# Plan change: batch 0's context addition, FFN layer norm and transposes move from after the attention of batch 3 into its late steps, with an added wait on the Pool engine

A Trainium2 kernel in raw Bass, reviewed for correctness before it was run.

## The reference

~~~python
import numpy as np
import jax
import jax.numpy as jnp
def _softmax(x, axis=-1):
    return jax.nn.softmax(x, axis=axis)
def _gelu(x):
    return jax.nn.gelu(x, approximate=True)
def _silu(x):
    return jax.nn.silu(x)
def _sigmoid(x):
    return jax.nn.sigmoid(x)
def _layernorm(x, axis=-1, eps=1e-05):
    m = jnp.mean(x, axis=axis, keepdims=True)
    v = jnp.var(x, axis=axis, keepdims=True)
    return (x - m) / jnp.sqrt(v + eps)
def _scatter_add(tgt, idx, src, axis=0):
    return tgt.at[idx].add(src)
def _segment_sum(src, seg, n):
    return jax.ops.segment_sum(src, seg, n)
kernel_name = 'mk_decoder_preln_d1_seqx_r4_db1b48'
def setup_inputs(seed: int=0):
    np.random.seed(seed)
    _w = jnp.asarray
    def _rec_inputs():
        import jax
        import jax.numpy as jnp
        _rk = jax.random.key(seed)
        x = 6.313e-05 + 0.9998 * jax.random.normal(jax.random.fold_in(_rk, 1), (4, 1024, 256), jnp.float32)
        _lenS = 1024 - jax.random.randint(jax.random.fold_in(_rk, 7), (4,), 0, max(1, 1024 // 4) + 1, jnp.int32)
        _lenS2 = 77 - jax.random.randint(jax.random.fold_in(_rk, 8), (4,), 0, max(1, 77 // 4) + 1, jnp.int32)
        _ctx_1024P = jax.random.normal(jax.random.fold_in(_rk, 11), (4, 16, 256), jnp.float32)
        _ctx_1024c = jax.random.dirichlet(jax.random.fold_in(_rk, 511), 0.3 * jnp.ones((16,), jnp.float32), (4, 77))
        _ctx_1024t = jnp.einsum('bsk,bkd->bsd', _ctx_1024c, _ctx_1024P)
        _ctx_1024t = _ctx_1024t * jax.lax.rsqrt(jnp.mean(jnp.square(_ctx_1024t)) + 1e-12) * 0.953939
        ctx_1024 = -0.000214406 + 1.00034 * (_ctx_1024t + 0.3 * jax.random.normal(jax.random.fold_in(_rk, 611), (4, 77, 256), jnp.float32))
        return (x, ctx_1024)
    x, ctx_1024 = _rec_inputs()
    def _L0_attn_setup():
        import jax, jax.numpy as jnp
        import numpy as np
        EPS = 1e-05
        NUM_HEADS = 16
        FEATURE_DIM = 16
        CHUNK = 64
        def _phi(x):
            f = x.shape[-1]
            return (x[..., :, None] * x[..., None, :]).reshape(*x.shape[:-1], f * f)
        key = jax.random.key(seed)
        ks = jax.random.split(key, 5)
        b, l, d = (4, 512, 256)
        h, f = (NUM_HEADS, FEATURE_DIM)
        hd = d // h
        scale = 0.02
        return {'hidden_states': jax.random.normal(ks[0], (b, l, d), jnp.float32), 'Wq': jax.random.normal(ks[1], (d, h * f), jnp.float32) * scale, 'Wk': jax.random.normal(ks[2], (d, h * f), jnp.float32) * scale, 'Wv': jax.random.normal(ks[3], (d, h * hd), jnp.float32) * scale, 'Wo': jax.random.normal(ks[4], (h * hd, d), jnp.float32) * scale}
    _L0_attn_all = _L0_attn_setup()
    _L0_attn_in = {k: v for k, v in _L0_attn_all.items() if k in ('Wq', 'Wk', 'Wv', 'Wo')}
    del _L0_attn_all
    def _L0_xattn_setup():
        import jax, jax.numpy as jnp
        import numpy as np
        from jax import lax
        BIG = jnp.float32(1e+30)
        def _pairwise_euclidean(a, b):
            aa = jnp.sum(a * a, axis=-1)[:, None]
            bb = jnp.sum(b * b, axis=-1)[None, :]
            ab = a @ b.T
            return jnp.sqrt(jnp.maximum(aa + bb - 2.0 * ab, 0.0))
        def _dtw_cost(D):
            row0 = jnp.cumsum(D[0])
            def row_step(prev_row, d_row):
                first = d_row[0] + prev_row[0]
                def col_step(left, inp):
                    d_ij, up, diag = inp
                    r = d_ij + jnp.minimum(jnp.minimum(up, left), diag)
                    return (r, r)
                _, rest = lax.scan(col_step, first, (d_row[1:], prev_row[1:], prev_row[:-1]))
                row = jnp.concatenate([first[None], rest])
                return (row, row)
            _, rows = lax.scan(row_step, row0, D[1:])
            return jnp.concatenate([row0[None], rows], axis=0)
        def _backtrack(R, T1, T2):
            L = T1 + T2 - 1
            def step(carry, _):
                i, j, done = carry
                valid = jnp.logical_not(done)
                cd = jnp.where((i > 0) & (j > 0), R[jnp.maximum(i - 1, 0), jnp.maximum(j - 1, 0)], BIG)
                cu = jnp.where(i > 0, R[jnp.maximum(i - 1, 0), j], BIG)
                cl = jnp.where(j > 0, R[i, jnp.maximum(j - 1, 0)], BIG)
                choice = jnp.argmin(jnp.stack([cd, cu, cl]))
                ni = jnp.where(choice <= 1, i - 1, i)
                nj = jnp.where((choice == 0) | (choice == 2), j - 1, j)
                at_origin = (i == 0) & (j == 0)
                ni = jnp.where(at_origin, 0, ni)
                nj = jnp.where(at_origin, 0, nj)
                return ((ni, nj, done | at_origin), (i, j, valid))
            init = (jnp.int32(T1 - 1), jnp.int32(T2 - 1), jnp.bool_(False))
            _, (i_idx, j_idx, valid) = lax.scan(step, init, None, length=L)
            return (i_idx, j_idx, valid)
        def _align_one(small, large):
            T_small, d = small.shape
            T_large = large.shape[0]
            D = _pairwise_euclidean(small, large)
            R = _dtw_cost(D)
            i_idx, j_idx, valid = _backtrack(R, T_small, T_large)
            contrib = small[i_idx] * valid[:, None].astype(small.dtype)
            expanded = jnp.zeros((T_large, d), dtype=small.dtype).at[j_idx].add(contrib)
            return expanded
        key = jax.random.key(seed)
        k1, k2 = jax.random.split(key)
        teacher = jax.random.normal(k1, (16, 100, 256), dtype=jnp.float32)
        student = jax.random.normal(k2, (16, 150, 256), dtype=jnp.float32)
        return {'teacher_features': teacher, 'student_features': student}
    _L0_xattn_all = _L0_xattn_setup()
    _L0_xattn_in = {k: v for k, v in _L0_xattn_all.items() if k in ()}
    del _L0_xattn_all
    def _L0_ffn_setup():
        import jax, jax.numpy as jnp
        import numpy as np
        D_MODEL = 256
        EXPANSION = 4
        D_HIDDEN = D_MODEL * EXPANSION
        NUM_STAGES = int(np.log2(D_HIDDEN))
        def butterfly(y, weights, dim):
            lead = y.shape[:-1]
            for stage in range(weights.shape[0]):
                s = 2 ** stage
                nb = dim // (2 * s)
                yr = y.reshape(*lead, nb, 2, s)
                a = yr[..., 0, :]
                b = yr[..., 1, :]
                w = weights[stage].reshape(nb, s, 2, 2)
                na = w[..., 0, 0] * a + w[..., 0, 1] * b
                nb2 = w[..., 1, 0] * a + w[..., 1, 1] * b
                y = jnp.stack([na, nb2], axis=-2).reshape(*lead, dim)
            return y
        key = jax.random.key(seed)
        ks = jax.random.split(key, 6)
        B, S = (4, 512)
        x = jax.random.normal(ks[0], (B, S, D_MODEL), jnp.float32)
        W_exp = jax.random.normal(ks[1], (D_MODEL, D_HIDDEN), jnp.float32) * 0.02
        b_exp = jnp.zeros((D_HIDDEN,), jnp.float32)
        up_weights = jax.random.normal(ks[2], (NUM_STAGES, D_HIDDEN // 2, 2, 2), jnp.float32) * 0.02
        up_bias = jnp.zeros((D_HIDDEN,), jnp.float32)
        down_weights = jax.random.normal(ks[3], (NUM_STAGES, D_HIDDEN // 2, 2, 2), jnp.float32) * 0.02
        W_con = jax.random.normal(ks[4], (D_HIDDEN, D_MODEL), jnp.float32) * 0.02
        b_con = jnp.zeros((D_MODEL,), jnp.float32)
        down_bias = jnp.zeros((D_MODEL,), jnp.float32)
        return dict(x=x, W_exp=W_exp, b_exp=b_exp, up_weights=up_weights, up_bias=up_bias, down_weights=down_weights, W_con=W_con, b_con=b_con, down_bias=down_bias)
    _L0_ffn_all = _L0_ffn_setup()
    _L0_ffn_in = {k: v for k, v in _L0_ffn_all.items() if k in ('W_exp', 'b_exp', 'up_weights', 'up_bias', 'down_weights', 'W_con', 'b_con', 'down_bias')}
    del _L0_ffn_all
    return {'x': x, 'ctx_1024': ctx_1024, 'L0_attn_Wq': _L0_attn_in['Wq'], 'L0_attn_Wk': _L0_attn_in['Wk'], 'L0_attn_Wv': _L0_attn_in['Wv'], 'L0_attn_Wo': _L0_attn_in['Wo'], 'L0_ffn_W_exp': _L0_ffn_in['W_exp'], 'L0_ffn_b_exp': _L0_ffn_in['b_exp'], 'L0_ffn_up_weights': _L0_ffn_in['up_weights'], 'L0_ffn_up_bias': _L0_ffn_in['up_bias'], 'L0_ffn_down_weights': _L0_ffn_in['down_weights'], 'L0_ffn_W_con': _L0_ffn_in['W_con'], 'L0_ffn_b_con': _L0_ffn_in['b_con'], 'L0_ffn_down_bias': _L0_ffn_in['down_bias']}
def reference(x, ctx_1024, L0_attn_Wq, L0_attn_Wk, L0_attn_Wv, L0_attn_Wo, L0_ffn_W_exp, L0_ffn_b_exp, L0_ffn_up_weights, L0_ffn_up_bias, L0_ffn_down_weights, L0_ffn_W_con, L0_ffn_b_con, L0_ffn_down_bias):
    import jax
    import jax.numpy as jnp
    def _L0_attn_ref(hidden_states, Wq, Wk, Wv, Wo):
        import jax, jax.numpy as jnp
        import numpy as np
        EPS = 1e-05
        NUM_HEADS = 16
        FEATURE_DIM = 16
        CHUNK = 64
        def _phi(x):
            f = x.shape[-1]
            return (x[..., :, None] * x[..., None, :]).reshape(*x.shape[:-1], f * f)
        b, l, d = hidden_states.shape
        h, f = (NUM_HEADS, FEATURE_DIM)
        hd = d // h
        q = (hidden_states @ Wq).reshape(b, l, h, f).transpose(0, 2, 1, 3)
        k = (hidden_states @ Wk).reshape(b, l, h, f).transpose(0, 2, 1, 3)
        v = (hidden_states @ Wv).reshape(b, l, h, hd).transpose(0, 2, 1, 3)
        q = q * f ** (-0.5)
        n = l // CHUNK
        qc = q.reshape(b, h, n, CHUNK, f)
        kc = k.reshape(b, h, n, CHUNK, f)
        vc = v.reshape(b, h, n, CHUNK, hd)
        phi_q = _phi(qc)
        phi_k = _phi(kc)
        mask = jnp.tril(jnp.ones((CHUNK, CHUNK), dtype=q.dtype))
        def step(carry, inp):
            S, z = carry
            pq, pk, qi, ki, vi = inp
            inter_o = jnp.einsum('bhcf,bhfd->bhcd', pq, S)
            inter_z = jnp.einsum('bhcf,bhf->bhc', pq, z)
            A = jnp.einsum('bhcf,bhsf->bhcs', qi, ki) ** 2 * mask
            intra_o = jnp.einsum('bhcs,bhsd->bhcd', A, vi)
            intra_z = A.sum(-1)
            o = (inter_o + intra_o) / (inter_z + intra_z + EPS)[..., None]
            S = S + jnp.einsum('bhcf,bhcd->bhfd', pk, vi)
            z = z + pk.sum(2)
            return ((S, z), o)
        f2 = f * f
        S0 = jnp.zeros((b, h, f2, hd), q.dtype)
        z0 = jnp.zeros((b, h, f2), q.dtype)
        xs = (jnp.moveaxis(phi_q, 2, 0), jnp.moveaxis(phi_k, 2, 0), jnp.moveaxis(qc, 2, 0), jnp.moveaxis(kc, 2, 0), jnp.moveaxis(vc, 2, 0))
        _, o = jax.lax.scan(step, (S0, z0), xs)
        o = jnp.moveaxis(o, 0, 2).reshape(b, h, l, hd)
        o = o.transpose(0, 2, 1, 3).reshape(b, l, h * hd)
        return o @ Wo
    def _L0_xattn_ref(teacher_features, student_features):
        import jax, jax.numpy as jnp
        import numpy as np
        from jax import lax
        BIG = jnp.float32(1e+30)
        def _pairwise_euclidean(a, b):
            aa = jnp.sum(a * a, axis=-1)[:, None]
            bb = jnp.sum(b * b, axis=-1)[None, :]
            ab = a @ b.T
            return jnp.sqrt(jnp.maximum(aa + bb - 2.0 * ab, 0.0))
        def _dtw_cost(D):
            row0 = jnp.cumsum(D[0])
            def row_step(prev_row, d_row):
                first = d_row[0] + prev_row[0]
                def col_step(left, inp):
                    d_ij, up, diag = inp
                    r = d_ij + jnp.minimum(jnp.minimum(up, left), diag)
                    return (r, r)
                _, rest = lax.scan(col_step, first, (d_row[1:], prev_row[1:], prev_row[:-1]))
                row = jnp.concatenate([first[None], rest])
                return (row, row)
            _, rows = lax.scan(row_step, row0, D[1:])
            return jnp.concatenate([row0[None], rows], axis=0)
        def _backtrack(R, T1, T2):
            L = T1 + T2 - 1
            def step(carry, _):
                i, j, done = carry
                valid = jnp.logical_not(done)
                cd = jnp.where((i > 0) & (j > 0), R[jnp.maximum(i - 1, 0), jnp.maximum(j - 1, 0)], BIG)
                cu = jnp.where(i > 0, R[jnp.maximum(i - 1, 0), j], BIG)
                cl = jnp.where(j > 0, R[i, jnp.maximum(j - 1, 0)], BIG)
                choice = jnp.argmin(jnp.stack([cd, cu, cl]))
                ni = jnp.where(choice <= 1, i - 1, i)
                nj = jnp.where((choice == 0) | (choice == 2), j - 1, j)
                at_origin = (i == 0) & (j == 0)
                ni = jnp.where(at_origin, 0, ni)
                nj = jnp.where(at_origin, 0, nj)
                return ((ni, nj, done | at_origin), (i, j, valid))
            init = (jnp.int32(T1 - 1), jnp.int32(T2 - 1), jnp.bool_(False))
            _, (i_idx, j_idx, valid) = lax.scan(step, init, None, length=L)
            return (i_idx, j_idx, valid)
        def _align_one(small, large):
            T_small, d = small.shape
            T_large = large.shape[0]
            D = _pairwise_euclidean(small, large)
            R = _dtw_cost(D)
            i_idx, j_idx, valid = _backtrack(R, T_small, T_large)
            contrib = small[i_idx] * valid[:, None].astype(small.dtype)
            expanded = jnp.zeros((T_large, d), dtype=small.dtype).at[j_idx].add(contrib)
            return expanded
        return jax.vmap(_align_one)(teacher_features, student_features)
    def _L0_ffn_ref(x, W_exp, b_exp, up_weights, up_bias, down_weights, W_con, b_con, down_bias):
        import jax, jax.numpy as jnp
        import numpy as np
        D_MODEL = 256
        EXPANSION = 4
        D_HIDDEN = D_MODEL * EXPANSION
        NUM_STAGES = int(np.log2(D_HIDDEN))
        def butterfly(y, weights, dim):
            lead = y.shape[:-1]
            for stage in range(weights.shape[0]):
                s = 2 ** stage
                nb = dim // (2 * s)
                yr = y.reshape(*lead, nb, 2, s)
                a = yr[..., 0, :]
                b = yr[..., 1, :]
                w = weights[stage].reshape(nb, s, 2, 2)
                na = w[..., 0, 0] * a + w[..., 0, 1] * b
                nb2 = w[..., 1, 0] * a + w[..., 1, 1] * b
                y = jnp.stack([na, nb2], axis=-2).reshape(*lead, dim)
            return y
        h = jnp.einsum('bsd,dh->bsh', x, W_exp) + b_exp
        h = butterfly(h, up_weights, D_HIDDEN)
        h = jax.nn.gelu(h + up_bias, approximate=False)
        h = butterfly(h, down_weights, D_HIDDEN)
        y = jnp.einsum('bsh,hd->bsd', h, W_con) + b_con
        return y + down_bias
    x = x + _L0_attn_ref(_layernorm(x, axis=-1), L0_attn_Wq, L0_attn_Wk, L0_attn_Wv, L0_attn_Wo)
    x = x + _L0_xattn_ref(ctx_1024, _layernorm(x, axis=-1))
    x = x + _L0_ffn_ref(_layernorm(x, axis=-1), L0_ffn_W_exp, L0_ffn_b_exp, L0_ffn_up_weights, L0_ffn_up_bias, L0_ffn_down_weights, L0_ffn_W_con, L0_ffn_b_con, L0_ffn_down_bias)
    return x
_drawn_inputs = setup_inputs
def setup_inputs(seed=0):
    import zlib
    import numpy as np
    out = dict(_drawn_inputs(seed))
    spreads = {'L0_ffn_b_exp': (0.0, 0.1),
     'L0_ffn_up_bias': (0.0, 0.1),
     'L0_ffn_b_con': (0.0, 0.1),
     'L0_ffn_down_bias': (0.0, 0.1)}
    factors = {'L0_attn_Wq': 7.132, 'L0_attn_Wk': 6.892, 'L0_attn_Wv': 5.319, 'L0_attn_Wo': 5.216}
    for name, (base, spread) in spreads.items():
        noise = np.random.default_rng([zlib.crc32(name.encode()), seed]).standard_normal(out[name].shape)
        drawn = base * np.exp(spread * noise) if base else spread * noise
        out[name] = jnp.asarray(drawn.astype(out[name].dtype))
    for name, factor in factors.items():
        out[name] = (out[name] * factor).astype(out[name].dtype)
    return out
~~~

## The kernel before

This version passed the check below.

Parts that the change does not touch are left out, as marked.

~~~python
from contextlib import ExitStack
import concourse.bass as bass
from concourse import mybir
F32 = mybir.dt.float32
BF16 = mybir.dt.bfloat16
ALU = mybir.AluOpType
ACT = mybir.ActivationFunctionType
AX = mybir.AxisListType
P = 128
B, L, D = 4, 1024, 256
NH, HD = 16, 16
S = 77
HID = 1024
KD = D // P
TT = L // P
HALF = 512
HT = HID // P
NG = 4
GH = NH // NG
LEAD, LAST = 5, 8
PARTS = 3
Q_PART = [0, 0, 0, 1, 1, 2]
K_PART = [0, 1, 2, 0, 1, 0]
STACK = len(Q_PART) * HD
LN_EPS, Z_EPS = 1e-5, 1e-5
UPPER, LOWER = 39, 38
W_BLK, CB, EDGE = 26, 40, 8
MID, WIDE = W_BLK // 2, CB - EDGE
T = UPPER + W_BLK - 1
FINAL = UPPER - 2
SPAN = 64 + LOWER
BIG = 1e30
N_STAGE, LOW = 10, 7
DC = D + 1
CH, GRP, RING, HOLD = 8, 8, 16, 32
PAIR, WAYS, LANES = 2, 2, 128
A_PAIRS = 5
FILL = 32 * T * CB // P
def attention_steps():
    return [(g, qc, kt) for g in range(NG) for qc in range(L // HALF) for kt in range((qc + 1) * HALF // P)]
def norm_units(kind, b, gap=0):
    pause, all_tiles = [("pause",)] * gap, (kind, b, 0, TT)
    return ([("stats", kind, b, i) for i in range(TT // 2)] + [("variance",) + all_tiles] + pause + [("root",) + all_tiles] + pause
            + [("rstd",) + all_tiles] + [("normal", kind, b, i) for i in range(TT // 2)])
def half_norm(kind, turn, b, h, add, end):
    tiles = (kind, b, TT // 2 * h, TT // 2 * (h + 1))
    i, j = 2 * h, 2 * h + 1
    return (add + [("stats", kind, b, i), ("stats", kind, b, j), ("variance",) + tiles, ("root",) + tiles, ("rstd",) + tiles,
                   ("normal", kind, b, i), ("normal", kind, b, j), (turn, b, i), (turn, b, j)] + end)
def half_norms(kind, turn, b, adds, first=0):
    def part(h):
        tiles = (kind, b, TT // 2 * h, TT // 2 * (h + 1))
        i, j = 2 * h, 2 * h + 1
        return ([("stats", kind, b, i), ("stats", kind, b, j), ("variance",) + tiles, ("root",) + tiles],
                [("rstd",) + tiles, ("normal", kind, b, i), ("normal", kind, b, j), (turn, b, i), (turn, b, j)])
    (s0, n0), (s1, n1) = part(first), part(1 - first)
    a0, a1 = adds[2 * first:2 * first + 2], adds[2 - 2 * first:4 - 2 * first]
    return a0 + s0 + a1 + n0 + s1 + n1
def woven(parts, fill, weight=None):
    weight = weight or [1] * len(parts)
    out, done = [], 0
    for n, units in enumerate(parts):
        upto = len(fill) * sum(weight[:n + 1]) // sum(weight)
        out.append(units + fill[done:upto])
        done = upto
    return out
HALVED = ("qk", "value", "wo", "dist")
SIZE = dict(qk=17, value=17, wo=17, dist=34, turn_x=5, turn_s=5, turn_f=5, up=5, w1=5, down=9, chain=5, coef=9, context=2, order=2, w_exp=5,
            mix=9, bias=4, stats=3, variance=2, root=1, rstd=1, normal=3, pause=4)
def in_halves(units):
    return [v for u in units for v in ([("half",) + u, u] if u[0] in HALVED else [u])]
def spread(steps, fill, due=()):
    due = dict(due)
    fill = in_halves(fill)
    size = lambda u: SIZE[u[1]] / 2 if u[0] == "half" else SIZE[u[0]] / (2 if u[0] in HALVED else 1)
    total, done, out = sum(size(u) for u in fill), 0, []
    left = list(fill)
    for n, units in enumerate(steps):
        units = list(units)
        must = max([k + 1 for k, u in enumerate(left) if due.get(u, len(steps)) <= n], default=0)
        while left and (must > 0 or done + size(left[0]) / 2 <= total * (n + 1) / len(steps) or n == len(steps) - 1):
            done += size(left[0])
            units.append(left.pop(0))
            must -= 1
        out.append(units)
    return out
def flat(parts):
    return [u for units in parts for u in units]
def make_plan():
    ns = len(attention_steps())
    turns = lambda b: [("turn_x", b, i) for i in range(4)]
    front = lambda b, gap=2: norm_units("x", b, gap) + turns(b) + [("qk", b, i) for i in range(8)]
    values = lambda b: [("value", b, i) for i in range(TT // 2)]
    both = lambda b: [("scores", b, 0, a) for a in range(2)]
    wo = lambda b: [("wo", b, i) for i in range(TT // 2)]
    def back(b, gap=2):
        return norm_units("student", b, gap) + flat([("turn_s", b, 2 * h), ("turn_s", b, 2 * h + 1), ("dist", b, h)] for h in range(2))
    def half_back(b, h):
        return half_norm("student", "turn_s", b, h, wo(b)[2 * h:2 * h + 2], [("dist", b, h)])
    early = MID - MID % GRP
    warp = lambda w: ([("warp_start", w)] + [("forward", w, t) for t in range(T)] + [("moves", w), ("meet", w)]
                      + [("backward", w, t) for t in reversed(range(early, T))] + path(w, 1)
                      + [("backward", w, t) for t in reversed(range(early))] + path(w, 0))
    path = lambda w, h: [("path", PAIR * w + i, h) for i in range(PAIR)]
    along = lambda b: [("along", b, i) for i in range(TT // 2)]
    ready = lambda b: along(b) + norm_units("ffn", b) + [("turn_f", b, i) for i in range(4)] + [("base", b)]
    quick_ready = lambda b, first: half_norms("ffn", "turn_f", b, along(b), first) + [("base", b)]
    chain = lambda u: [("chain", u, k, 0) for k in range(1, LOW)] + [("chain", u, LOW - 1, 1)]
    pairs = lambda u, st: [("mix", u, st, r) for r in range(HT // 2)]
    up = [("up", m) for m in range(HT)]
    mixes = pairs(0, 8) + pairs(0, 9) + [("bias",)]
    down = ([("w1", i) for i in range(4)] + chain(1) + pairs(1, 9) + pairs(1, 8) + pairs(1, 7)
            + [("down", i) for i in range(HT // 2)])
    def steps_of(b):
        return [([("scores", b, n + 1, 0)] if n + 1 < ns else []) + ([("products", b, n - 1)] if n else [])
                + ([("scores", b, n + 1, 1)] if n + 1 < ns else []) for n in range(ns)] + [[("products", b, ns - 1)]]
    hidden = lambda b, h: [("hidden", b, h, m) for m in range(HT)]
    outs = lambda b, h: [("out", b, 2 * h + i) for i in range(TT // 4)]
    singles = lambda units: [[u] for u in units]
    qc = L // HALF
    whole, short = ns // NG, ns // NG // (qc + 1)
    value_due = lambda b: {("value", b, i): (2 * i if i < 2 else short + 2 * i) for i in range(TT // 2)}
    wo_due = lambda b: {("wo", b, i): whole + short - 1 if i < 2 else 2 * whole - 1 for i in range(TT // 2)}
    side = [("qk", 0, i) for i in range(8)]
    links = chain(0)
    wexp = [("w_exp", i) for i in range(4)]
    plan = norm_units("x", 0, 0) + [("bits",)] + turns(0) + [("coef", i) for i in range(3)] + side[:4]
    plan += flat([a, c] for a, c in zip(side[4:] + values(0)[:3], links)) + values(0)[3:] + wexp + both(0)
    for b, fill, due in ((0, up + [("context", i) for i in range(B)] + [("order", i) for i in range(B)] + front(1) + mixes + down, {}),
                         (1, values(1)[:2] + wo(0)[:2] + values(1)[2:] + wo(0)[2:] + front(2) + back(0), {**value_due(1), **wo_due(0)})):
        steps = steps_of(b)
        if b == 0:
            plan += flat(spread(steps[:-3], fill)) + flat(steps[-3:-1])
        else:
            plan += flat(spread(steps[:-8], fill, due)) + flat(spread(steps[-8:-1], half_back(1, 0)))
        plan += both(b + 1) + steps[-1]
    steps = steps_of(2)
    third = (spread(steps[:LEAD], values(2)[:2] + half_back(1, 1), value_due(2))
             + spread(steps[LEAD:-8], values(2)[2:] + front(3), {u: n - LEAD for u, n in value_due(2).items()})
             + steps[-8:-2] + [steps[-2] + both(3)] + steps[-1:])
    steps = steps_of(3)
    fourth = spread(steps[:-LAST], values(3)[:2] + wo(2)[:2] + values(3)[2:] + wo(2)[2:] + back(2), {**value_due(3), **wo_due(2)})
    plan += flat(third[:LEAD]) + flat(woven(third[LEAD:] + fourth, warp(0))) + flat(spread(steps[-LAST:-1], half_back(3, 0))) + steps[-1]
    second = warp(1)
    plan += half_back(3, 1) + quick_ready(0, 0)
    rest = [hidden(0, 0) + hidden(0, 1), ready(1), outs(0, 0) + outs(0, 1), hidden(1, 0) + hidden(1, 1), outs(1, 0) + outs(1, 1)]
    pieces = singles(rest[0][:HT]) + woven(singles(rest[0][HT:]), rest[1]) + singles(rest[2] + rest[3] + rest[4])
    plan += flat(woven(pieces, second, [4 if piece[0][0] == "out" else 1 for piece in pieces])) + quick_ready(2, 1)
    plan += hidden(2, 1) + flat(woven(singles(hidden(2, 0)), ready(3))) + outs(2, 1) + outs(2, 0)
    plan += hidden(3, 0) + hidden(3, 1) + outs(3, 0) + outs(3, 1)
    return plan
ON_SCALAR = ("turn_x", "qk", "value", "turn_s", "turn_f", "dist")
ITEM_KINDS = ("context", "order", "w_exp", "turn_x", "qk", "value", "wo", "turn_s", "dist", "coef", "chain", "up", "w1", "down", "along", "turn_f", "out")
def layer(nc, x, ctx_in, Wq, Wk, Wv, Wo, W_exp, b_exp, up_w, up_b, down_w, W_con, b_con, down_b, out):
    steps = attention_steps()
    NS = len(steps)
    diag = [n for n, (g, qc, kt) in enumerate(steps) if kt * P >= qc * HALF]
    last_of = [n for n, (g, qc, kt) in enumerate(steps) if (kt + 1) * P == (qc + 1) * HALF]
    NO = len(last_of)
    def span(n):
        g, qc, kt = steps[n]
        q0 = max(qc * HALF, kt * P)
        return q0, (qc + 1) * HALF - q0
    plan = make_plan()
    item_of = {u: k for k, u in enumerate(u for u in plan if u[0] in ITEM_KINDS)}
    normals = [u for u in plan if u[0] == "normal"]
    normal_of = {u[1:]: k for k, u in enumerate(normals)}
    turn_of = {"x": "turn_x", "student": "turn_s", "ffn": "turn_f"}
    hidden_of = {u[1:]: k for k, u in enumerate(u for u in plan if u[0] == "hidden")}
    out_of = {u[1:]: k for k, u in enumerate(u for u in plan if u[0] == "out")}
    def last_turn(kind, b):
        return max((u for u in plan if u[0] == turn_of[kind] and u[1] == b), key=plan.index)
    def hidden_end(b, h):
        return max(hidden_of[b, h, m] for m in range(HT)) + 1
    norm_of = {u[1:]: k for k, u in enumerate(u for u in plan if u[0] == "variance")}
    def ready(*unit):
        return item_of[unit] + 1
    def made(*unit):
        return item_of[unit] // 2 + 1
    def bank(*unit):
        return item_of[unit] % 2
    qk_dram = nc.dram_tensor("qk_parts", (B, 2, PARTS, D, L), BF16, kind="Internal").ap()
    dist_dram = nc.dram_tensor("dist", (B // PAIR, WAYS, PAIR, 32 * T * CB), F32, kind="Internal").ap()
    path_dram = nc.dram_tensor("path", (B // PAIR, WAYS, PAIR, 32 * T * CB), F32, kind="Internal").ap()
    def by_lane(dram, w):
        return dram[w].rearrange("y i (l t c) -> (y i l) t c", l=32, t=T)
    def by_row(dram, b, way):
        return dram[b // PAIR, way, b % PAIR, 0:W_BLK * (T + 1) * CB].rearrange("(w t c) -> t w c", w=W_BLK, t=T + 1)[0:UPPER - way]
    def by_row_mirrored(dram, b):
        first = (W_BLK - 1) * CB
        return dram[b // PAIR, 1, b % PAIR, first:first + W_BLK * (T - 1) * CB].rearrange("(w t c) -> t w c", w=W_BLK, t=T - 1)[0:LOWER]
    def rows_of(way):
        return slice(64 * way, 64 * way + UPPER - way)
    with ExitStack() as ctx:
        def sb(name, shape, dt=F32):
            return ctx.enter_context(nc.sbuf_tensor(name, shape, dt))
        def sem(name):
            return ctx.enter_context(nc.semaphore(name))
        X = sb("X", [P, B, TT, D])
        CTX = sb("CTX", [SPAN, B, D])
        CTXT = sb("CTXT", [P, B, KD, SPAN])
        AA = sb("AA", [SPAN, B])
        IDENT = sb("IDENT", [P, P])
        ONES = sb("ONES", [P, SPAN])
        WOP = sb("WOP", [P, 2, D])
        BIAS = sb("BIAS", [P, D])
        BEFF = sb("BEFF", [P, HT])
        ZT = sb("ZT", [P, HALF // 32])
        MIXA = sb("MIXA", [P, 8, DC])
        FOLD = sb("FOLD", [P, 8 * DC + HT * P + 2 * LOW * 2 * HT + 2 * 4 * 3 * 4 + 2 * HT])
        W2E = sb("W2E", [P, HT, DC])
        MORE = sb("MORE", [P, 2 * CH * CB + GRP * CB // 2])
        STATS = sb("STATS", [P, TT, 6])
        MV = sb("MV", [P, TT, 2])
        VE = sb("VE", [P, TT])
        SD = sb("SD", [P, TT])
        RS = sb("RS", [P, TT])
        CORNER = sb("CORNER", [LANES, 1])
        LASTROW = sb("LASTROW", [LANES, T - FINAL])
        KEEP = sb("KEEP", [LANES, T - FINAL])
        PLACE = sb("PLACE", [LANES, CB + 1])
        FIRST = sb("FIRST", [LANES, CB + 1], BF16)
        XX = sb("XX", [P, TT * D + KD * L])
        XN = XX[:, 0:TT * D].rearrange("p (t d) -> p t d", t=TT)
        XNT = XX[:, TT * D:TT * D + KD * L].rearrange("p (k t) -> p k t", k=KD)
        ARENA = sb("ARENA", [P, ARENA_WORDS])
# ... lines 227 to 234 left out
        MATRIX = view(HT * P, of=FOLD).rearrange("p (m k) -> p m k", m=HT)
        COEFL = view(2 * LOW * 2 * HT, of=FOLD).rearrange("p (u s v m) -> p u s v m", u=2, s=LOW, v=2)
        COEFH = view(2 * 4 * 3 * 4 + 2 * HT, of=FOLD)
        at[0] = 0
        KIND = view(T * CB // 2, BF16, FOLD)[0:LANES].rearrange("p (t c) -> p t c", t=T)
        forwards = at[0]
        ROWS = view((HOLD + 1) * (CB + 1), of=FOLD)[0:LANES].rearrange("p (t c) -> p t c", t=HOLD + 1)
        MINS = view(RING * CB, of=FOLD)[0:LANES].rearrange("p (t c) -> p t c", t=RING)
        at[0] = forwards
        REACH = view(RING * (CB + 1) // 2, BF16, FOLD)[0:LANES].rearrange("p (t c) -> p t c", t=RING)
        TWO = view(RING * CB // 2, BF16, FOLD)[0:LANES].rearrange("p (t c) -> p t c", t=RING)
        UPTO = view(GRP * CB // 2, BF16, FOLD)[0:LANES].rearrange("p (t c) -> p t c", t=GRP)
        TURNED = view(2 * GRP * CB, of=FOLD)[0:LANES].rearrange("p (u t c) -> p u t c", u=2, t=GRP)
        at[0] = 0
        DSK = view(2 * CH * CB, of=MORE)[0:LANES].rearrange("p (u t c) -> p u t c", u=2, t=CH)
        LEFT = view(GRP * CB // 2, BF16, MORE)[0:LANES].rearrange("p (t c) -> p t c", t=GRP)
        at[0] = 0
        ENDROW = view(CB + 1, of=MORE)[0:LANES]
        OTHER = view(CB, of=MORE)[0:LANES]
        CROSS = view(CB, of=MORE)[0:LANES]
        TOTAL = view(CB, of=MORE)[0:LANES]
        SCORE = view(CB, of=MORE)[0:LANES]
        BEST = view(2, of=MORE)[0:LANES]
        LANE = view(32, of=MORE)[0:LANES]
        ALLOF = view(32, of=MORE)[0:LANES]
        ONE = view(2, of=MORE)[0:LANES]
        at[0] = 0
        MARK = view(2 * GRP * CB, of=MORE)[0:LANES].rearrange("p (u t c) -> p u t c", u=2, t=GRP)
# ... lines 263 to 266 left out
        QP = view(2 * 2 * PARTS * L // 2, BF16).rearrange("p (m s c t) -> p m s c t", m=2, s=2, c=PARTS)
        parts_end, at[0] = at[0], 0
        BACK = [view_back()] * B
        at[0] = parts_end
        R1 = view(HALF)
        WQKV = view(KD * 3 * D).rearrange("p (k n) -> p k n", k=KD)
        before_path = at[0] - HALF - KD * 3 * D
        SPARE = view(PAIR * (W_BLK * CB - L))
        operands = at[0]
        at[0] = before_path
        PT = view(PAIR * W_BLK * CB)[0:SPAN].rearrange("p (b t) -> p b t", b=PAIR)
        at[0] = operands
        QST = view(2 * GH * L // 2, BF16).rearrange("p (u j t) -> p u j t", u=2, j=GH)
        KST = view(2 * GH * L // 2, BF16).rearrange("p (u j t) -> p u j t", u=2, j=GH)
        V1 = view(TT * NH * 32).rearrange("p (t h e) -> p t h e", t=TT, h=NH)
        A = view(A_PAIRS * 2 * HALF).rearrange("p (u j q) -> p u j q", u=A_PAIRS, j=2)
        ONT = view(2 * L).rearrange("p (g t) -> p g t", g=2)
        TR = view(HALF).rearrange("p (t e) -> p t e", e=32)
        BIAS2 = TR.rearrange("p t e -> p (t e)")[:, 0:D]
        TB = view(2 * HALF).rearrange("p (q t e) -> p q t e", q=2, e=32)
        ZERO = TB.rearrange("p q t e -> p (q t e)")[:, 0:FILL]
        WE = A
        at[0] = operands
        HGE = view(2 * HT * HALF).rearrange("p (u m t) -> p u m t", u=2, m=HT)
        OUTB = view(2 * 2 * D).rearrange("p (u t d) -> p u t d", u=2, t=2)
        XFT = [XNT, view(KD * L).rearrange("p (k t) -> p k t", k=KD)]
        XB = view(TT * D).rearrange("p (t d) -> p t d", t=TT)
        RAWL = W2E.rearrange("p m d -> p (m d)")[0:2 * LOW * HT, 0:256].rearrange("p (q k) -> p k q", k=4)
        RAWH = W2E.rearrange("p m d -> p (m d)")[0:24, 256:768].rearrange("p (q k) -> p k q", k=4)
        ROWB = W2E.rearrange("p m d -> p (m d)")[0:2 * HT, 768:768 + P]
        QUADS = MATRIX.rearrange("p m k -> p (m k)")[0:64, 0:4 * 2 * LOW * HT].rearrange("p (k u s m) -> p k u s m", k=4, u=2, s=LOW)
        PICK = W1R.rearrange("p m d -> p (m d)")[:, 0:4 * LOW * 2 * HT].rearrange("p (i u s v m) -> p i u s v m", i=2, u=2, s=LOW, v=2)
        BIT = W1R.rearrange("p m d -> p (m d)")[:, 512:512 + 2 * LOW].rearrange("p (x s) -> p x s", x=2)
        WIDEN = W1R.rearrange("p m d -> p (m d)")[0:64, 640:640 + LOW * P].rearrange("p (s q) -> p s q", s=LOW)
        CHOOSE = W2E.rearrange("p m d -> p (m d)")[:, 0:3 * 2 * P].rearrange("p (u v q) -> p u v q", u=3, v=2)
        LEVEL = [W2E.rearrange("p m d -> p (m d)")[:, 896:896 + 256], W2E.rearrange("p m d -> p (m d)")[:, 1152:1152 + 512]]
        W1E = MIXA.rearrange("p r d -> p (r d)")[:, 0:KD * HID].rearrange("p (k h) -> p k h", k=KD)
        psS = ctx.enter_context(nc.psum_tensor("psS", [P, 2, 2, HALF], F32))
        psO = ctx.enter_context(nc.psum_tensor("psO", [P, 2, HALF], F32))
        psW = ctx.enter_context(nc.psum_tensor("psW", [P, 2, HALF], F32))
# ... lines 307 to 318 left out
        s_sd = sem("s_sd")
        s_xn = sem("s_xn")
        s_part1 = sem("s_part1")
        s_split = sem("s_split")
# ... lines 323 to 356 left out
        s_out = [sem("s_out_even"), sem("s_out_odd")]
        chains = [u for u in plan if u[0] == "chain" and u[3] == 0]
        chain_of = {u[1:3]: k for k, u in enumerate(chains)}
        def level(u, k):
# ... lines 361 to 372 left out
        HOME = {(0, 7): (None, W1R), (0, 8): (W1R, W2E), (0, 9): (W2E, W1R),
                (1, 9): (W1R, W2E), (1, 8): (W2E, W1R), (1, 7): (W1R, W2E)}
        mix_of = {u[1:]: k for k, u in enumerate(u for u in plan if u[0] == "mix" or (u[0] == "up" and u[1] % 2))}
        def mixed(u, st, r):
            return mix_of[(2 * r + 1,) if (u, st) == (0, LOW) else (u, st, r)] + 1
        block = ctx.enter_context(nc.Block())
        @block.sync
        def _(sp):
# ... lines 381 to 430 left out
            def path_in(b, late):
                if b < PAIR:
                    sp.wait_ge(s_ready, ready("value", B - 1, TT // 2 - 1))
                    sp.wait_ge(s_split, 8 * B)
                else:
                    sp.wait_ge(s_ready, ready("along", b - PAIR, TT // 2 - 1))
                groups = T // GRP - (0 if late else early // GRP)
                for i in range(2):
# ... lines 439 to 454 left out
            early = MID - MID % GRP
            place = {u: k for k, u in enumerate(plan)}
            first = [max(place["qk", b, 3], place["scores", b - 1, 3 * NS // NG, 0]) if b else 0 for b in range(B)]
            late = [max(place["qk", b, 7], place["scores", b - 1, NS - 1, 1]) if b else 0 for b in range(B)]
            for at_unit, u in enumerate(plan):
                kind = u[0]
                if kind == "qk" and u[2] % 4 == 3:
# ... lines 462 to 488 left out
            for i in range(2):
                sp.wait_ge(s_out[i], 16 * B * TT // 4)
        @block.gpsimd
        def _(pool):
# ... lines 493 to 502 left out
            pool.wait_ge(s_const, n_const[0])
            const(pool.affine_select(out=IDENT[:], in_=IDENT[:], compare_op=ALU.not_equal, fill=1.0, base=0,
                                     pattern=[[-1, P]], channel_multiplier=1))
            for q in range(PAIR * WAYS):
                pool.wait_ge(s_const, n_const[0])
                const(pool.affine_select(out=CORNER[:], in_=CORNER[:], compare_op=ALU.not_equal, fill=0.0,
                                         base=-32 * q, pattern=[[0, 1]], channel_multiplier=1))
            assert n_const[0] == N_CONST
            for st in range(LOW):
# ... lines 512 to 514 left out
            def lane_tables():
# ... lines 516 to 518 left out
                    ins.then_inc(s_lanes, 1)
                    count[0] += 1
                    pool.wait_ge(s_lanes, count[0])
                step(pool.memset(LASTROW[:], 0.0))
                step(pool.memset(KEEP[:], 1.0))
                for q in range(PAIR * WAYS):
                    lanes, way = slice(32 * q, 32 * q + 32), q // PAIR
                    step(pool.affine_select(out=LASTROW[lanes], in_=LASTROW[lanes], compare_op=ALU.not_equal, fill=1.0,
                                            base=1 - way, pattern=[[-1, n]], channel_multiplier=1))
                    step(pool.affine_select(out=KEEP[lanes], in_=KEEP[lanes], compare_op=ALU.is_ge, fill=0.0,
                                            base=1 - way, pattern=[[-1, n]], channel_multiplier=1))
                    step(pool.iota(PLACE[lanes], [[2 * way - 1, CB + 1]], 1 if way else 2 * L, CB if way else -CB,
                                   allow_small_or_imprecise_dtypes=True))
                    step(pool.affine_select(out=LASTROW[lanes, 0:1], in_=LASTROW[lanes, 0:1], compare_op=ALU.is_ge, fill=1.0,
                                            base=W_BLK - 1, pattern=[[0, 1]], channel_multiplier=-1))
            def x_in(b):
                pool.dma_start(X[:, b], x[b].rearrange("(t p) d -> p t d", p=P)).then_inc(s_x_in[b], 16)
            def choose(n):
                _, g, k, _ = chains[n]
                st = LOW - 1 - k if g == 0 else k
                if n < 3:
                    pool.wait_ge(s_ready, ready("coef", 1))
                elif g == 1:
                    pool.wait_ge(s_pair, mixed(0, N_STAGE - 1, HT // 2 - 1))
                if n >= 3:
                    old = chains[n - 3]
                    pool.wait_ge(s_ready, ready(*old) if old[2] < LOW - 1 else ready("chain", old[1], LOW - 1, 1))
                for v in range(2):
                    pool.tensor_copy(CHOOSE[:, n % 3, v].rearrange("p (h x l) -> p h x l", x=2, l=1 << st),
                                     IDENT[:].rearrange("p (h x l) -> p h x l", x=2, l=1 << st)[:, :, v].unsqueeze(2).to_broadcast(
                                         [P, P >> (st + 1), 2, 1 << st])).then_inc(s_choose, 1)
            def mask(b, n, a):
                pair = 2 * (b * NS + n) + a
                pool.wait_ge(s_sq, pair + 1)
                blk = A[:, pair % A_PAIRS, :, 0:P]
                pool.affine_select(out=blk, in_=blk, compare_op=ALU.is_ge, fill=0.0, base=0,
                                   pattern=[[0, 2], [1, P]], channel_multiplier=-1).then_inc(s_mask, 1)
            for u in plan:
                kind = u[0]
                if kind == "scores" and u[2] in diag:
                    mask(*u[1:])
                elif kind == "turn_s" and u[1] % PAIR == 0 and u[2] == 0:
                    b = u[1]
                    pool.wait_ge(s_parts_out, 64 * max(b + 2, 3))
                    if b:
                        for h in range(2):
                            pool.wait_ge(s_dist_out[b - 1][h], 16 * WAYS)
                    pool.memset(BACK[b][3][0:SPAN, 0:EDGE], BIG)
                    pool.memset(BACK[b][3][0:SPAN, EDGE + L:], BIG).then_inc(s_edge, 1)
                elif kind == "base":
                    b = u[1]
                    if b:
                        for i in range(2):
                            pool.wait_ge(s_free[bank("out", b - 1, i)], max(made("out", b - 1, i), made("out", b - 1, i + 2)))
                    pool.wait_ge(s_xn, max(normal_of["ffn", b, i] for i in range(TT // 2)) + 1)
                    pool.wait_ge(s_bias, 1)
                    pool.tensor_tensor(out=XB, in0=X[:, b], in1=BIAS[:].unsqueeze(1).to_broadcast([P, TT, D]), op=ALU.add
                                       ).then_inc(s_base, 1)
                elif kind == "coef" and u[1] == 1:
                    for n in range(2):
                        choose(n)
                elif u == ("value", 0, 0):
                    x_in(1)
                    lane_tables()
                elif kind == "qk" and u[1] in (1, 2) and u[2] == 0:
                    x_in(u[1] + 1)
                elif kind == "chain" and u[3] == 0:
                    n = chain_of[u[1:3]] + 2
                    if n < len(chains) and chains[n][1] == u[1]:
                        choose(n)
                elif kind == "bias":
                    for n in range(LOW - 1, LOW + 1):
                        choose(n)
                elif kind == "w1" and u[1] == 3:
                    for i in range(4):
                        pool.wait_ge(s_free[bank("w1", i)], made("w1", i))
                    pool.dma_start(W1R[:, :, 0:D], W_con.rearrange("(m p) d -> p m d", p=P)).then_inc(s_wcon_in, 16)
        @block.scalar
        def _(act):
            for u in plan:
                kind = u[0]
                if kind == "root":
                    _, what, b, t0, t1 = u
                    act.wait_ge(s_var, norm_of[u[1:]] + 1)
                    nc.scalar.activation(SD[:, t0:t1], VE[:, t0:t1], ACT.Sqrt).then_inc(s_sd, 1)
                elif kind == "turn_x":
                    _, b, i = u
                    h, k = i // 2, i % 2
                    act.wait_ge(s_ready, ready(*u))
                    nc.scalar.activation(XNT[:, k, h * HALF:(h + 1) * HALF], psW[:, bank(*u)], ACT.Copy).then_inc(s_free[bank(*u)], 1)
                elif kind == "qk":
                    _, b, i = u
                    m, s, h = i // 4, (i // 2) % 2, i % 2
                    if i == 0 and b:
                        act.wait_ge(s_parts_out, 64 * b)
                    if i == 0 and b == 3:
                        act.wait_ge(s_dist_out[1][0], 16 * WAYS)
                        act.wait_ge(s_dist_out[1][1], 16 * WAYS)
                    act.wait_ge(s_ready, ready(*u))
                    nc.scalar.activation(QP[:, m, s, 0, h * HALF:(h + 1) * HALF], psW[:, bank(*u)], ACT.Copy,
                                         scale=0.25 if s == 0 else 1.0).then_inc(s_part1, 1)
                elif kind == "scores":
                    _, b, n, a = u
                    q0, N = span(n)
                    G = b * NS + n
                    act.wait_ge(s_qk, 2 * G + a + 1)
                    if 2 * G + a >= A_PAIRS:
                        act.wait_ge(s_av, (2 * G + a - A_PAIRS) // 2 + 1)
                    nc.scalar.activation(A[:, (2 * G + a) % A_PAIRS, :, 0:N], psS[:, a, :, 0:N], ACT.Square).then_inc(s_sq, 1)
                elif kind == "value":
                    _, b, i = u
# ... lines 630 to 634 left out
                elif kind == "turn_s":
# ... lines 636 to 640 left out
                    SNT, SQT = BACK[b][0:2]
                    nc.scalar.activation(SNT[:, k, h * HALF:(h + 1) * HALF], psW[:, bank(*u)], ACT.Copy)
                    nc.scalar.activation(SQT[:, k, h * HALF:(h + 1) * HALF], psW[:, bank(*u)], ACT.Square).then_inc(s_free[bank(*u)], 1)
                elif kind == "turn_f":
                    _, b, i = u
                    h, k = i // 2, i % 2
                    act.wait_ge(s_ready, ready(*u))
                    nc.scalar.activation(XFT[b % 2][:, k, h * HALF:(h + 1) * HALF], psW[:, bank(*u)], ACT.Copy).then_inc(s_free[bank(*u)], 1)
                elif kind == "dist":
# ... lines 650 to 654 left out
                    DSQ, DN = BACK[b][2:4]
# ... lines 656 to 695 left out
        def _(dve):
# ... lines 697 to 703 left out
            def heads_out(b, n):
                g, qc, kt = steps[n]
                o = b * NO + last_of.index(n)
                if (b, n) == (0, last_of[0]):
# ... lines 708 to 805 left out
            def mark(w, g):
# ... lines 807 to 818 left out
                nc.vector.stream_shuffle(TURNED[64:128, n % 2], MARK[64:128, n % 2][:, :, ::-1], MIRROR).then_inc(s_path, 1)
            for u in plan:
                kind = u[0]
                if kind in ITEM_KINDS and kind not in ON_SCALAR and not (kind == "up" and u[1] % 2 == 0):
# ... lines 823 to 843 left out
                elif kind == "stats":
                    _, what, b, i = u
                    if what == "x" and i == 0:
                        dve.wait_ge(s_x_in[b], 16)
                    if what == "student":
                        dve.wait_ge(s_free[bank("wo", b, i)], made("wo", b, i))
                    if what == "ffn":
                        dve.wait_ge(s_free[bank("along", b, i)], made("along", b, i))
                    for t in (2 * i, 2 * i + 1):
                        ins = nc.vector.bn_stats(STATS[:, t], X[:, b, t])
# ... lines 854 to 867 left out
                elif kind == "normal":
                    _, what, b, i = u
                    order = normal_of[u[1:]]
                    if order and order % 4 == 0:
                        dve.wait_ge(s_ready, ready(*last_turn(*normals[order - 1][1:3])))
                    for t in (2 * i, 2 * i + 1):
                        ins = nc.vector.tensor_scalar(XN[:, t], X[:, b, t], MV[:, t, 0:1], RS[:, t:t + 1],
                                                      ALU.subtract, ALU.mult)
                    ins.then_inc(s_xn, 1)
                elif kind == "qk":
                    _, b, i = u
# ... lines 879 to 894 left out
                elif kind == "products":
                    if u[2] in last_of:
                        heads_out(*u[1:])
                elif kind in ("wo", "along"):
                    _, b, i = u
                    xs = X[:, b, 2 * i:2 * i + 2]
# ... lines 901 to 990 left out
        def _(pe):
# ... lines 992 to 994 left out
            def scores(b, n, a):
                g, qc, kt = steps[n]
                q0, N = span(n)
                G = b * NS + n
# ... lines 999 to 1006 left out
            def products(b, n):
                g, qc, kt = steps[n]
                q0, N = span(n)
                G = b * NS + n
# ... lines 1011 to 1022 left out
                ins.then_inc(s_av, 1)
            halved = {u[1:] for u in plan if u[0] == "half"}
            for u in plan:
                begins, ends = u not in halved, u[0] != "half"
# ... lines 1027 to 1031 left out
                if kind in ITEM_KINDS:
                    if item_of[u] >= 2 and begins:
                        pe.wait_ge(s_free[bank(*u)], item_of[u] // 2)
                    W = psW[:, bank(*u)]
# ... lines 1036 to 1044 left out
                elif kind == "w_exp":
                    if u[1] == 0:
                        pe.wait_ge(s_we_in, 16)
                    for r in range(2):
                        for k in range(KD):
                            o = r * D + k * P
                            ins = nc.tensor.transpose(W[:, o:o + P], we[:, k, (2 * u[1] + r) * P:(2 * u[1] + r + 1) * P], IDENT[:])
                elif kind in ("turn_x", "turn_s", "turn_f"):
                    _, b, i = u
                    h, k = i // 2, i % 2
                    what = {"turn_x": "x", "turn_s": "student", "turn_f": "ffn"}[kind]
                    pe.wait_ge(s_xn, normal_of[what, b, 2 * h + 1] + 1)
                    for t in range(4):
                        ins = nc.tensor.transpose(W[:, t * P:(t + 1) * P], XN[:, 4 * h + t, k * P:(k + 1) * P], IDENT[:])
# ... lines 1059 to 1090 left out
                elif kind == "dist":
                    _, b, h = u
                    cols = slice(h * HALF, (h + 1) * HALF)
                    SNT, SQT = BACK[b][0:2]
# ... lines 1095 to 1138 left out
                elif kind == "w1":
# ... lines 1140 to 1142 left out
                    for r in range(4):
                        ins = nc.tensor.transpose(W[:, r * P:(r + 1) * P], W1R[:, 4 * h + r, k * P:(k + 1) * P], IDENT[:])
                elif kind == "along":
                    _, b, i = u
                    for late in range(2):
# ... lines 1148 to 1152 left out
                elif kind == "hidden":
                    _, b, h, m = u
                    n = hidden_of[b, h, m]
                    if m == 0:
                        pe.wait_ge(s_free[bank("turn_f", b, 2 * h + 1)], made("turn_f", b, 2 * h + 1))
                    if n >= 4:
                        pe.wait_ge(s_gelu, n - 3)
# ... lines 1160 to 1174 left out
N_CONST = 6 + 1 + PAIR * WAYS
ARENA_WORDS = 29216
FROM_LEFT = [W_BLK] + list(range(W_BLK - 1)) + list(range(W_BLK, 32))
MIRROR = list(reversed(range(W_BLK))) + list(range(W_BLK, 32))
FROM_RIGHT = list(range(1, 32)) + [31]
_INS = ['x', 'ctx_1024', 'L0_attn_Wq', 'L0_attn_Wk', 'L0_attn_Wv', 'L0_attn_Wo', 'L0_ffn_W_exp', 'L0_ffn_b_exp',
        'L0_ffn_up_weights', 'L0_ffn_up_bias', 'L0_ffn_down_weights', 'L0_ffn_W_con', 'L0_ffn_b_con', 'L0_ffn_down_bias']
def kernel(**inputs):
# ... lines 1183 to 1187 left out
    for name in _INS:
        a = np.ascontiguousarray(inputs[name])
        arrays[f"in_{name}"] = a
        args.append(nc.dram_tensor(f"in_{name}", a.shape, mybir.dt.from_np(a.dtype), kind="ExternalInput").ap())
    args.append(nc.dram_tensor("out_0", (B, L, D), F32, kind="ExternalOutput").ap())
# ... lines 1193 to 1196 left out
~~~

## The change

The change fills the late attention steps of batch 3 with work that used to stand alone after attention. Warp 0 now finishes 14 plan entries earlier. The `along`, FFN norm and `turn_f` units of batch 0 are woven into those entries, so that `hidden(0, ·)` can start as soon as attention ends. `("base", 0)` stays behind attention, because XB shares arena space with the attention operands. An extra `s_xn` wait keeps the Pool engine behind the last student norm of batch 3.

~~~diff
--- before.py
+++ after.py
@@ -16,9 +16,9 @@
 HALF = 512
 HT = HID // P
 NG = 4
 GH = NH // NG
-LEAD, LAST = 5, 8
+LEAD, LAST, READY = 5, 8, 14
 PARTS = 3
 Q_PART = [0, 0, 0, 1, 1, 2]
 K_PART = [0, 1, 2, 0, 1, 0]
 STACK = len(Q_PART) * HD
@@ -139,11 +139,13 @@
              + spread(steps[LEAD:-8], values(2)[2:] + front(3), {u: n - LEAD for u, n in value_due(2).items()})
              + steps[-8:-2] + [steps[-2] + both(3)] + steps[-1:])
     steps = steps_of(3)
     fourth = spread(steps[:-LAST], values(3)[:2] + wo(2)[:2] + values(3)[2:] + wo(2)[2:] + back(2), {**value_due(3), **wo_due(2)})
-    plan += flat(third[:LEAD]) + flat(woven(third[LEAD:] + fourth, warp(0))) + flat(spread(steps[-LAST:-1], half_back(3, 0))) + steps[-1]
+    prepared = half_norms("ffn", "turn_f", 0, along(0), 0)
+    plan += flat(third[:LEAD]) + flat(woven(third[LEAD:] + fourth[:-READY], warp(0))) + flat(woven(fourth[-READY:], prepared))
+    plan += flat(spread(steps[-LAST:-1], half_back(3, 0))) + steps[-1]
     second = warp(1)
-    plan += half_back(3, 1) + quick_ready(0, 0)
+    plan += half_back(3, 1) + [("base", 0)]
     rest = [hidden(0, 0) + hidden(0, 1), ready(1), outs(0, 0) + outs(0, 1), hidden(1, 0) + hidden(1, 1), outs(1, 0) + outs(1, 1)]
     pieces = singles(rest[0][:HT]) + woven(singles(rest[0][HT:]), rest[1]) + singles(rest[2] + rest[3] + rest[4])
     plan += flat(woven(pieces, second, [4 if piece[0][0] == "out" else 1 for piece in pieces])) + quick_ready(2, 1)
     plan += hidden(2, 1) + flat(woven(singles(hidden(2, 0)), ready(3))) + outs(2, 1) + outs(2, 0)
@@ -570,8 +572,10 @@
                     if b:
                         for i in range(2):
                             pool.wait_ge(s_free[bank("out", b - 1, i)], max(made("out", b - 1, i), made("out", b - 1, i + 2)))
                     pool.wait_ge(s_xn, max(normal_of["ffn", b, i] for i in range(TT // 2)) + 1)
+                    if b == 0:
+                        pool.wait_ge(s_xn, normal_of["student", B - 1, TT // 2 - 1] + 1)
                     pool.wait_ge(s_bias, 1)
                     pool.tensor_tensor(out=XB, in0=X[:, b], in1=BIAS[:].unsqueeze(1).to_broadcast([P, TT, D]), op=ALU.add
                                        ).then_inc(s_base, 1)
                 elif kind == "coef" and u[1] == 1:
~~~

## The check

The check is the build for the chip, then a run in the instruction-level simulator with its race detector on. The run must end, and the outputs must be finite and agree with the reference within bounds. The ways it can end:

A. it passes
B. a data race: two accesses to the same memory (SBUF, PSUM or DRAM) that nothing orders, a PSUM bank conflict among them
C. a semaphore race: a wait that different increments can meet, or an increment or clear that is not ordered with a wait and can change what the wait sees
D. deadlock or hang: instructions wait on each other for ever, whether the build finds the cycle, the simulator stops, or the run times out
E. NaN or inf turns up in an output or on the way
F. wrong values: finite, but they differ from the reference by more than the check allows
G. a read of memory that was never written or still holds another tile's data, or an access out of bounds
H. the build refuses the kernel: no space, an operand or instruction that the hardware rules do not allow, or a check of the builder such as low-precision accumulation
I. the chip stops the program with an error

## The review, before the run

The greatest risk is XN. One tile holds the student norm of batch 2 and, now, the FFN norm of batch 0, and both are in progress in the same entries. The order of units there has to be computed.

**Where back(2) lands.** `steps_of(3)` has 49 entries, so `fourth` has 41. The fill is 68 (value) + 68 (wo) + 44 (norm with pauses) + 20 (`turn_s`) + 68 (dist) = 268, or 6.537 per entry. A unit is placed when `done + size/2 <= total * (n + 1) / len(steps)`.
- The last student normal: 178.5, entry 27.
- `turn_s(2,0)`: 182.5, entry 27. `turn_s(2,1)`: 187.5, entry 28.
- `turn_s(2,2)`: 226.5, entry 34.
- `turn_s(2,3)`: 231.5, which exceeds 35·6.537 = 228.8, so entry 35.

The due dates only pull value and wo units earlier. They do not move these.

**Where prepared lands.** It has 22 units over entries 27 to 40, with `upto = 22*(n+1)//14`.
- Indices 9 and 10, `normal(ffn,0,0)` and `normal(ffn,0,1)`: n=6, entry 33.
- Index 11, `turn_f(0,0)`: n=7 (upto 12), at the end of entry 34.
- Index 12, `turn_f(0,1)`: entry 35, after that entry's own units.

The plan order is therefore normal(ffn,0,0), normal(ffn,0,1), turn_s(2,2), turn_f(0,0), turn_s(2,3).

**The waits on XN.** The normals before ffn 0 are x0, x1, x2, s0, s1, x3 and s2, four each, so `normal(ffn,0,0)` has order 28. Since 28 % 4 == 0, VectorE runs `dve.wait_ge(s_ready, ready(*last_turn(*normals[order - 1][1:3])))`. `normals[27]` is student 2, so the wait is for `turn_s(2,3)`.

`s_ready` counts TensorE items in plan order, and `turn_f(0,0)` is an earlier item than `turn_s(2,3)`. TensorE at `turn_f(0,0)` runs `pe.wait_ge(s_xn, normal_of[what, b, 2 * h + 1] + 1)`, which is `s_xn >= 30`. Only normals 28 and 29 can raise it from 28 to 30, and VectorE is parked in front of normal 28.

Each engine is in order, so this is a cycle: VectorE waits for `turn_s(2,3)`, which is behind `turn_f(0,0)`, which waits for VectorE. No other engine raises `s_xn`. Timing cannot help.

By data alone the order would be legal. ffn normals 0 and 1 write tiles 0 to 3, whose student readers are at entries 27 and 28. The wait is for the whole student norm and is too coarse for a half-wise interleaving. The old plan was safe because all of `turn_s(3,·)` came before the FFN units.

**Checked and found safe up to that point.**
- STATS, MV, VE, SD, RS: student 2 finishes its normals in entry 27, the first ffn stats come in entry 28, and they wait on `s_free` for `along(0,i)`, whose add VectorE does after those normals. ScalarE's root is ordered by `s_var` and `s_sd`.
- XNT as `XFT[0]`: its last readers are `value(3,·)`, done by entry 10. ScalarE waits for `ready(turn_f)`, a later item.
- PT over R1/WQKV: `path_in` waits for `ready("value", B - 1, TT // 2 - 1)` and `s_split >= 8*B`.
- Warp 0 now spans 71 parts. Its 135 units put the first path unit near `fourth[21]`, after `value(3,3)` at entry 10, so SP does not wait on later work.
- `along(0)` follows both path halves of warp 0 in the plan.
- psW banks and `s_free` counts come from `item_of` of the new plan, so they follow the move.
- `("base", 0)`: the added `s_xn` wait reaches 36, past student 3. Order 32 waits for `turn_f(0,3)`, which precedes it.
- Shapes, dtypes and numerics are unchanged.

The place that deserves the least trust is the `order % 4 == 0` wait in `normal`, against the position of `turn_f(0,0)` ahead of `turn_s(2,3)`.

A 5%, B 3%, C 1%, D 88%, E 0%, F 1%, G 1%, H 1%, I 0%.

Forecast: D.

## The result

The version deadlocked.

~~~text
DeadlockException: Deadlock detected!
simulate(): machine quiescent with 36 timeline(s) still parked — deadlock:
  core 0 I-1147: parked on SemWait { wait: SyncWait { sync_type: semaphore, id: 124, ant_name: Some("s_sq"), wait_mode: sem_ge_imm, wait_value: Some(361), wait_reg: None }, receive_overhead_ns: 35 }
  core 0 I-1149: parked on DeviceAcquire { device: Engine { engine: Pool, component: WAIT_STAGE }, role: OTHER, parts: DeviceParts { mask: 65535, mode: 0 } }
  core 0 I-1151: parked on DeviceAcquire { device: Engine { engine: Pool, component: WAIT_STAGE }, role: OTHER, parts: DeviceParts { mask: 65535, mode: 0 } }
  core 0 I-1153: parked on DeviceAcquire { device: Engine { engine: Pool, component: WAIT_STAGE }, role: OTHER, parts: DeviceParts { mask: 65535, mode: 0 } }
  core 0 I-1155: parked on DeviceAcquire { device: Engine { engine: Pool, component: WAIT_STAGE }, role: OTHER, parts: DeviceParts { mask: 65535, mode: 0 } }
  core 0 I-1157: parked on DeviceAcquire { device: Engine { engine: Pool, component: WAIT_STAGE }, role: OTHER, parts: DeviceParts { mask: 65535, mode: 0 } }
  core 0 I-1159: parked on DeviceAcquire { device: Engine { engine: Pool, component: WAIT_STAGE }, role: OTHER, parts: DeviceParts { mask: 65535, mode: 0 } }
  core 0 I-1161: parked on DeviceAcquire { device: Engine { engine: Pool, component: WAIT_STAGE }, role: OTHER, parts: DeviceParts { mask: 65535, mode: 0 } }
  core 0 I-1163: parked on DeviceAcquire { device: Engine { engine: Pool, component: WAIT_STAGE }, role: OTHER, parts: DeviceParts { mask: 65535, mode: 0 } }
  core 0 I-1171: parked on DeviceAcquire { device: Engine { engine: Pool, component: ISSUE_QUEUE }, role: OTHER, parts: DeviceParts { mask: 65535, mode: 0 } }
  core 0 I-2591: parked on SemWait { wait: SyncWait { sync_type: semaphore, id: 111, ant_name: Some("s_ready"), wait_mode: sem_ge_imm, wait_value: Some(142), wait_reg: None }, receive_overhead_ns: 8 }
  core 0 I-2593: parked on DeviceAcquire { device: Engine { engine: Activation, component: WAIT_STAGE }, role: OTHER, parts: DeviceParts { mask: 65535, mode: 0 } }
  core 0 I-414: parked on SemWait { wait: SyncWait { sync_type: semaphore, id: 129, ant_name: Some("s_dn"), wait_mode: sem_ge_imm, wait_value: Some(6), wait_reg: None }, receive_overhead_ns: 0 }
  core 0 I-4685: parked on SemWait { wait: SyncWait { sync_type: semaphore, id: 111, ant_name: Some("s_ready"), wait_mode: sem_ge_imm, wait_value: Some(143), wait_reg: None }, receive_overhead_ns: 7 }
  core 0 I-4686: parked on Dev
~~~

## The repair

A later version passed the same check. Against the failing version:

~~~diff
--- before.py
+++ after.py
@@ -133,21 +133,21 @@
             plan += flat(spread(steps[:-3], fill)) + flat(steps[-3:-1])
         else:
             plan += flat(spread(steps[:-8], fill, due)) + flat(spread(steps[-8:-1], half_back(1, 0)))
         plan += both(b + 1) + steps[-1]
     steps = steps_of(2)
     third = (spread(steps[:LEAD], values(2)[:2] + half_back(1, 1), value_due(2))
              + spread(steps[LEAD:-8], values(2)[2:] + front(3), {u: n - LEAD for u, n in value_due(2).items()})
              + steps[-8:-2] + [steps[-2] + both(3)] + steps[-1:])
     steps = steps_of(3)
-    fourth = spread(steps[:-LAST], values(3)[:2] + wo(2)[:2] + values(3)[2:] + wo(2)[2:] + back(2), {**value_due(3), **wo_due(2)})
+    fourth = spread(steps[:-LAST - READY], values(3)[:2] + wo(2)[:2] + values(3)[2:] + wo(2)[2:] + back(2), {**value_due(3), **wo_due(2)})
     prepared = half_norms("ffn", "turn_f", 0, along(0), 0)
-    plan += flat(third[:LEAD]) + flat(woven(third[LEAD:] + fourth[:-READY], warp(0))) + flat(woven(fourth[-READY:], prepared))
+    plan += flat(third[:LEAD]) + flat(woven(third[LEAD:] + fourth, warp(0))) + flat(woven(steps[-LAST - READY:-LAST], prepared))
     plan += flat(spread(steps[-LAST:-1], half_back(3, 0))) + steps[-1]
     second = warp(1)
     plan += half_back(3, 1) + [("base", 0)]
     rest = [hidden(0, 0) + hidden(0, 1), ready(1), outs(0, 0) + outs(0, 1), hidden(1, 0) + hidden(1, 1), outs(1, 0) + outs(1, 1)]
     pieces = singles(rest[0][:HT]) + woven(singles(rest[0][HT:]), rest[1]) + singles(rest[2] + rest[3] + rest[4])
     plan += flat(woven(pieces, second, [4 if piece[0][0] == "out" else 1 for piece in pieces])) + quick_ready(2, 1)
     plan += hidden(2, 1) + flat(woven(singles(hidden(2, 0)), ready(3))) + outs(2, 1) + outs(2, 0)
     plan += hidden(3, 0) + hidden(3, 1) + outs(3, 0) + outs(3, 1)
     return plan
~~~

## Why

**The fault.** The old tail of `fourth` still carried the end of `back(2)`: the last student normal, the turns and the distances of batch 2. The change wove `prepared`, the FFN norm and turns of batch 0, into those same entries with `flat(woven(fourth[-READY:], prepared))`. Both norms use XN.

The relevant plan order is:
- entry 33: `normal(ffn,0,0)`, `normal(ffn,0,1)`
- entry 34: `turn_s(2,2)`, `turn_f(0,0)`
- entry 35: `scores(3,36,0)`, `turn_s(2,3)`

**The cycle.** `normal(ffn,0,0)` has order 28, after seven norms of four normals each. So VectorE runs `dve.wait_ge(s_ready, ready(*last_turn(*normals[order - 1][1:3])))`. `normals[27]` belongs to student 2, so the wait is for `turn_s(2,3)`, which comes later in the plan.

On TensorE, `turn_f(0,0)` stands before `turn_s(2,3)`. It runs `pe.wait_ge(s_xn, normal_of[what, b, 2 * h + 1] + 1)`, which needs 30. `s_xn` stands at 28, and the next two increments come from the normals that VectorE has not started. VectorE waits for a TensorE item that lies behind one waiting for VectorE.

**The numbers in the message.** The items before `turn_f(0,0)` are:

| Plan section | Items |
|---|---|
| opening | 30 |
| batch 0 fill | 43 |
| batch 1 | 31 |
| `third` | 21 |
| `fourth`: four values, four wo, `turn_s(2,0..2)`, `dist(2,0)` | 12 |
| `along(0)` | 4 |
| total | 141 |

So `ready(turn_f(0,0))` is 142 and `ready(turn_s(2,3))` is 143.
- I-2591 waits on `s_ready` for 142. That is ScalarE's wait for `turn_f(0,0)`.
- I-4685 waits for 143. That is the value of VectorE's wait.
- I-1147 waits on `s_sq` for 361, which is pair 360, or 2·(3·48+36)+0. This is the mask of `scores(3,36,0)`, which ScalarE reaches only after `turn_f(0,0)`.

I-414 waits on `s_dn` for 6. The lines of `s_dn` are left out, but the sixth `dist` is `dist(2,1)`, which follows `turn_s(2,3)`.

**The repair.** `spread(steps[:-LAST - READY], ...)` puts all value, wo and `back(2)` units of this section into entries 0 to 26. `flat(woven(steps[-LAST - READY:-LAST], prepared))` weaves `prepared` into bare attention steps. `turn_s(2,3)` now precedes `normal(ffn,0,0)`, so the same wait names an earlier item.

This is a cure by order; no wait is weakened. `woven(third[LEAD:] + fourth, warp(0))` only follows the new length: `fourth` now has the 27 entries that `fourth[:-READY]` had. The `pool.wait_ge` added for `base` stays and has no part in the deadlock.

A wait on only the student turns that read the overwritten tiles might also break the cycle. That is not run.

**Not settled.** The message is cut off, so TensorE's own parked line is not shown. The engine of I-4685 is not named either; the count identifies it. The lines that raise `s_ready` are left out.

## On a chip

Yes: VectorE and TensorE, and the streams that wait on them, would stop in the same way on a chip, since the cycle consists of in-order engines and semaphore waits that nothing else in the printed code can meet. The Trainium skill, "Debugging Trainium Hangs", lists an unsatisfiable set of semaphore waits among the causes of a kernel hang, and such a run ends as an execution timeout. No chip run is shown; this rests on that page and the code.

## The review in hindsight

The review was right, and named a cycle that fits every printed line of the message. The deciding step was to compute where the two fills land: `turn_s(2,3)` at 231.5 against 228.8, so entry 35, and `turn_f(0,0)` at `upto` 12, so entry 34. With that order fixed, the `order % 4 == 0` wait could be read as a wait for a later TensorE item.

It also said correctly that the data alone would have allowed this order, and that the wait covers a whole norm.

It did not count the item numbers. Doing so gives 142 and 143, the two values in the message. It relied on TensorE raising `s_ready` in plan order, from lines that are left out; the result agrees. No real flaw shows.

## What to carry to other kernels

When a plan generator interleaves two phases that share a buffer, write out the merged order of writers and readers, and check that every wait names a unit that no engine reaches only after the waiter. A reuse wait that covers a whole phase closed no cycle here while the phases were sequential, and can close one once they are woven by halves. Positions set by size fractions must be computed: here the cycle hung on one entry.
